# A change to a kernel

A Trainium2 kernel in raw Bass. Each change is traced through the code before it is run; then its result is given, and at the end why.

## The inputs

From the reference program:

~~~python
kernel_name = 'mk_early_fusion_d1_tok_img768_r4_b605f3'
~~~

The reference program's inputs, by name, type and shape:

~~~text
x: float32 [32, 3, 96, 96]
txt: float32 [32, 128, 192]
L0_tok_ln_gamma: float32 [3840]
L0_tok_ln_beta: float32 [3840]
L0_tok_W: float32 [192, 3840]
L0_tok_b: float32 [192]
L0_attn_w_key: float32 [512, 192]
L0_attn_w_value: float32 [512, 192]
L0_attn_w_query: float32 [512, 192]
L0_attn_w_gate: float32 [8, 192]
L0_attn_w_out: float32 [192, 512]
L0_ffn_norm_w: float32 [192]
L0_ffn_router_w: float32 [8, 192]
L0_ffn_gate_w: float32 [8, 384, 192]
L0_ffn_up_w: float32 [8, 384, 192]
L0_ffn_down_w: float32 [8, 192, 384]
~~~

## The kernel

This version passes the check below. Parts that the changes do not touch are left out, as marked.

~~~python
import itertools
from contextlib import ExitStack
import concourse.bass as bass
from concourse import mybir
ALU = mybir.AluOpType
ACT = mybir.ActivationFunctionType
AX = mybir.AxisListType
F32 = mybir.dt.float32
F32R = mybir.dt.float32r
BF16 = mybir.dt.bfloat16
I32 = mybir.dt.int32
U32 = mybir.dt.uint32
P = 128
# ... lines 14 to 17 left out
NPATCH = GRID * GRID
# ... lines 19 to 21 left out
SEQ = 164
TQ = 4
TILES = SEQ // TQ
PTILES = NPATCH // TQ
CHUNK = 16
HEAD_S = 3 * CHUNK
CT_TILES = CHUNK // TQ
CHUNKS = -(-SEQ // CHUNK)
# ... lines 30 to 32 left out
NE = 8
DE = 384
FC = DE // P
REGION = TILES * P + P
SLOTS = TILES * 2 + NE - 1
TAB = SLOTS + 2
# ... lines 39 to 45 left out
C_MASK = C_TOK + TILES
C_EXP = C_MASK + CHUNK
C_SLOT = C_EXP + NE
C_DEST = C_SLOT + TAB
C_PAD = C_DEST + TILES
# ... lines 51 to 53 left out
C_ALL = C_PICK + CHUNK
# ... lines 55 to 57 left out
Q_STAT = Q_GB + 2 * WCOLS
Q_ALL = Q_STAT + 24
EARLY = (0, 1, 2, 5, 6)
LATE = (3, 4, 7, 8)
DROW = D + 3
TOKENS = B * SEQ
# ... lines 64 to 70 stand in the diff
UNITS = DOWN_UNITS + 3 * NE
RING = 3
PATCH_BANK = (0, 1, 5, 6)
# ... lines 74 to 80 stand in the diff
        self.eng, self.sem, self.base, self.n = eng, sem, 0, 0
    def mark(self, ins):
        self.n += 1
        return ins.then_inc(self.sem, 1)
    def wait(self):
        self.eng.wait_ge(self.sem, self.base + self.n)
    def wait_apart(self):
        self.wait()
        self.eng.nop(nofuse=True)
    def link(self, ins):
        self.mark(ins)
        self.wait()
def build(nc, pixels, bands, text, W, bias, attn_w, par, norm_w, router_w, gu_w, down_w, consts, out):
    with ExitStack() as ctx:
# ... lines 95 to 104 left out
        def sb(name, shape, dt=F32):
            n = 4 if dt != BF16 else 2
            for s in shape[1:]:
                n *= s
            return at(name, shape, dt, room(n))
        def sem(name):
            return ctx.enter_context(nc.semaphore(name))
        r_w = room(NE * 3 * 2 * DE * 4 + NE * FC * 2 * D * 4)
        r_hres = room(TILES * D * 4)
# ... lines 114 to 143 left out
        hres = at("hres", [P, TILES * D], F32, r_hres)
# ... lines 145 to 147 left out
        xfd = [at(f"xf{p}", [P, CT_TILES, DROW], F32, r_gh + 9280 + 3136 * p) for p in range(XBUF)]
# ... lines 149 to 155 left out
        ysb = [at(f"ysb{i}", [P, D], F32, (r_ffn + 16384 if i < 2 else r_gh + 6144 - 1536) + 768 * i) for i in range(DEPTH)]
        ylo = [at(f"ylo{i}", [P, D], F32, r_ffn + 17920 + 768 * i) for i in range(2)]
        yall = at("yall", [P, TILES * 2 * D], F32, r_w)
        yall4 = yall[:].rearrange("p (k n d) -> p k n d", k=2, d=D)
        r_fix = top[0]
        top[0] = r_gh
        tab = sb("tab", [P, 2, TAB], I32)
        slotf = sb("slotf", [P, 3, TAB])
# ... lines 164 to 169 stand in the diff
        assert top[0] <= r_gh + 6144
        top[0] = r_fix
        cst = sb("cst", [P, C_ALL])
        ident = sb("ident", [P, P])
        ltri = sb("ltri", [P, P], BF16)
        onesb = sb("onesb", [P, P], BF16)
# ... lines 176 to 193 left out
        mvt = sb("mvt", [P, TILES, 2])
        lt = sb("lt", [P, 6, TILES])
# ... lines 196 to 206 left out
        idxf = sb("idxf", [P, TILES * 2])
        lowx = sb("lowx", [P, TILES])
        rankf = sb("rankf", [P, TILES * 2])
# ... lines 210 to 212 left out
        selw = at("selw", [P, (PTILES + 2) * (NPATCH + TQ)], F32, r_xT0)
        selw3 = selw[:].rearrange("p (t s) -> p t s", s=NPATCH + TQ)[:, :, 0:TQ]
        selb = at("selb", [P, PTILES + 2, TQ], F32, r_xT0 + 4 * (PTILES + 2) * (NPATCH + TQ))
        zrow = sb("zrow", [P, DROW])
        oh = sb("oh", [P, 64])
        ohm = sb("ohm", [P, 64])
# ... lines 219 to 221 left out
        posu = [sb(f"posu{p}", [P, 8], U32) for p in range(XBUF)]
        dnow = [sb(f"dnow{i}", [P, 1], U32) for i in range(2)]
        xs = [sb(f"xs{i}", [P, 2 * P + 3]) for i in range(2)]
        xs += [at(f"xs{i}", [P, 2 * P + 3], F32, r_ffn + 19456 + 1056 * (i - 2)) for i in range(2, DEPTH)]
        prow = xs[0][0:NPATCH, 0:D]
        disp = nc.dram_tensor("disp", [(NE + 1) * REGION, DROW], F32, kind="Internal").ap()
# ... lines 228 to 242 left out
        s_pool = sem("pool_steps")
# ... lines 244 to 261 left out
        s_sc, s_sm = sem("scores_mm"), sem("scores_masked")
        s_rt, s_rows = sem("rows_mm"), sem("rows_out")
        s_o, s_h2, s_z, s_nu, s_ns, s_st0 = (sem(n) for n in (
            "attn_mm", "h2_ready", "router_sums", "state_mm", "state_ready", "state_zeroed"))
        s_v2, s_sd2, s_s2, s_xf = sem("var2"), sem("std2"), sem("rstd2"), sem("xf_ready")
        s_e, s_pf, s_pos, s_upd = (sem(n) for n in ("onehots", "prefix_mm", "positions", "residual_ready"))
# ... lines 268 to 273 stand in the diff
            "xsT_mm", "xsT_high", "xsT_low", "gate_up_mm", "silu", "hidden"))
        s_ht, s_hth, s_htl, s_dn, s_y = (sem(n) for n in (
            "hiddenT_mm", "hiddenT_high", "hiddenT_low", "down_mm", "y_ready"))
        s_ylo = sem("down_low_out")
        s_exp, s_w, s_dest, s_dnow = (sem(n) for n in (
            "softmax_exp", "weights_ready", "result_rows", "result_rows_copied"))
        s_yg = [sem(f"results_in{i}") for i in range(len(LOADS) - 1)]
        s_fin, s_wts, s_scaled, s_out = sem("final_ready"), sem("softmax_ready"), sem("results_scaled"), [sem("out_stored_sp"), sem("out_stored_act")]
        y_rows = ydram[0:2 * TOKENS, :].rearrange("(p n k) d -> p n k d", n=TILES, k=2)
# ... lines 283 to 289 left out
        def pipeline(eng, step, parts, ahead, peel=0):
            first, last = -max(ahead), SLOTS - 1 - min(ahead)
            lo = -min(ahead) + (-min(ahead)) % 2 + peel
            n = (SLOTS - max(ahead) - lo) // DEPTH
            def there(k):
                return "".join(p for p, a in zip(parts, ahead) if 0 <= k + a < SLOTS)
            for k in range(first, lo):
                step(k, k % DEPTH, there(k))
            with eng.Fori(0, n) as i:
                for b in range(DEPTH):
                    step(DEPTH * i + (lo + b), (lo + b) % DEPTH)
            for k in range(lo + DEPTH * n, last + 1):
                step(k, k % DEPTH, there(k))
# ... lines 303 to 309 left out
        def nt(c):
            return min(CT_TILES, TILES - CT_TILES * c)
        def scattered(c):
            return 32 * (c // XBUF)
# ... lines 314 to 324 left out
        def store_group(eng, side, t):
            n = min(GROUP, TILES - t)
# ... lines 327 to 331 left out
        def _(sp):
            def weights_in(i):
                a, b = WPIECE[i], WPIECE[i + 1]
                sp.dma_start(wraw[:, a:b, :], W[:, a:b, :]).then_inc(s_wraw[i], 16)
            def pixels_in(i, rows, cols):
                sp.dma_start(imgT[:, rows, cols], pixels[:, rows, cols]).then_inc(s_img[i], 16)
            sp.dma_start(qpar[:], par).then_inc(s_par, 16)
# ... lines 339 to 345 left out
            for i in range(2):
                sp.dma_start(band[i][:], bands[:, i]).then_inc(s_band[i], 16)
            pixels_in(3, slice(0, 4), 3)
            pixels_in(4, slice(4, 6), slice(0, 4))
            sp.dma_start(hres3[:, PTILES:TILES, :], text).then_inc(s_txt, 16)
            sp.wait_ge(s_wprep, 4)
            sp.wait_ge(s_prod, WCOLS)
            for q in range(TQ):
                sp.dma_start(x0[32 * q:32 * q + 32, :], text[32 * q]).then_inc(s_x0, 16)
            for i in range(2):
                sp.wait_ge(s_sq, 12 + 9 * i)
                sp.dma_start(band[i][:], bands[:, 2 + i]).then_inc(s_band[2 + i], 16)
                if i == 0:
                    pixels_in(5, slice(6, 8), slice(0, 4))
                    sp.dma_start(aw[:], attn_w).then_inc(s_attw, 16)
            sp.wait_ge(s_sq, 30)
            sp.wait_ge(s_pat, PTILES)
            sp.dma_start(wd4[:, :, 1, :].bitcast(F32), down_w).then_inc(s_rawd, 16)
            for e in range(NE):
                sp.dma_start(wa5[:, e, 1].bitcast(F32), gu_w[0:P, e]).then_inc(s_rawm[e], 16)
            sp.wait_ge(s_kv, 4 * NH)
            for r in range(2 * NE):
                if r >= RING:
                    sp.wait_ge(s_lo, DOWN_UNITS + 3 * ((r - RING) // 2) + (r - RING) % 2 + 2)
                for half in range(2):
# ... lines 371 to 399 stand in the diff
            for g in range(len(LOWER) - 1):
                load_lower(sp, g)
            for b in range(2):
                sp.wait_ge(s_ys[b], 16 * ((SLOTS + 1 - b) // 2))
            for g in range(0, len(LOADS) - 1, 2):
                load_results(sp, g)
            for t in range(0, TILES, GROUP):
                store_group(sp, 0, t)
            for side in range(2):
                sp.wait_ge(s_out[side], 16 * 2 * -(-TILES // GROUP))
        @block.scalar
        def _(act):
            act.dma_start(cst[:], consts).then_inc(s_cst, 16)
# ... lines 413 to 444 left out
            def std_text(g):
                act.wait_ge(s_v1, g + 1)
                nc.scalar.activation(of_group(std1, g), of_group(mvt[:, :, 1], g), ACT.Sqrt,
                                     bias=cst[:, C_EPS:C_EPS + 1]).then_inc(s_sd1, 1)
# ... lines 449 to 453 left out
            for p in range(9):
# ... lines 455 to 463 left out
                if p == 2:
                    act.wait_ge(s_v0, 1)
                    nc.scalar.activation(sx[:, 0:1], mv0[:, 1:2], ACT.Sqrt, bias=cst[:, C_EPS:C_EPS + 1]).then_inc(s_sd0, 1)
# ... lines 467 to 496 left out
            def xT_out(c, half):
# ... lines 498 to 500 left out
                w = P * min(2, nt(c) - 2 * half)
# ... lines 502 to 520 left out
            def std2(c):
# ... lines 522 to 524 left out
                nc.scalar.activation(sq[:, 1, 0:nt(c)], v, ACT.Sqrt, scale=1.0 + RMS_EPS,
                                     bias=cst[:, C_EPS + 1:C_EPS + 2]).then_inc(s_sd2, 1)
            def norm2(c):
                act.wait_ge(s_s2, c + 1)
                n, x = nt(c), c % XBUF
                if c >= XBUF:
                    for j in range(n):
                        act.wait_ge(s_scat[x][j], scattered(c))
                nc.scalar.copy(xfd[x][:, 0:n, D + 1:DROW],
                               cst[:, C_DEST + 4 * c:C_DEST + 4 * c + n].unsqueeze(2).to_broadcast([P, n, 2]))
                nc.scalar.copy(xfd[x][:, 0:n, D], lowx[:, 4 * c:4 * c + n])
                for j in range(n):
                    nc.scalar.activation(xfd[c % XBUF][:, j, 0:D], hres3[:, 4 * c + j, :], ACT.Identity,
                                         scale=rs[:, c, 1, j:j + 1], bias=bb[:, c, 1, j:j + 1]).then_inc(s_xf, 1)
            def add_norm2(c):
                for j in range(nt(c)):
# ... lines 541 to 562 left out
            for c in range(CHUNKS):
# ... lines 564 to 569 left out
                if c != 1 and c + 1 < CHUNKS and nt(c + 1) > 2:
# ... lines 571 to 589 left out
            nc.scalar.activation(top8[:, 0:8 * TILES], top8[:, 0:8 * TILES], ACT.Exp).then_inc(s_exp, 1)
            nc.scalar.preload_act_table_set("silu_and_others")
            def step(k, r, parts="xsht"):
# ... lines 593 to 602 left out
                if "t" in parts:
                    o = 1 - b
                    act.wait_ge(s_dn, k)
                    if not isinstance(k, int) or k > 2:
                        act.wait_ge(s_y, k - 2)
                    nc.scalar.copy(ylo[o][:], bank[6 + o][:, D:2 * D]).then_inc(s_ylo, 1)
            pipeline(act, step, "xsht", (2, 1, 0, -1), peel=2)
            for b in range(2):
                act.wait_ge(s_ys[b], 16 * ((SLOTS + 1 - b) // 2))
            for g in range(1, len(LOADS) - 1, 2):
                load_results(act, g)
            act.wait_ge(s_wts, 1)
            for g in range(len(LOADS) - 1):
                act.wait_ge(s_yg[g], 16)
                for n in range(LOADS[g], LOADS[g + 1]):
                    nc.scalar.activation(yall4[:, 1, n, :], yall4[:, 1, n, :], ACT.Copy,
                                         scale=wts[:, 2 * n + 1:2 * n + 2]).then_inc(s_scaled, 1)
                if g > 4:
                    store_group(act, 1, GROUP * (g - 5))
            for t in range(GROUP * (len(LOADS) - 6), TILES, GROUP):
                store_group(act, 1, t)
        @block.gpsimd
        def _(pool):
            pool.memset(onesf[:], 1.0).then_inc(s_pool, 1)
            pool.memset(ident[:], 0.0).then_inc(s_pool, 1)
            pool.memset(onesb[:], 1.0).then_inc(s_pool, 1)
            pool.memset(ltri[:], 1.0).then_inc(s_pool, 1)
            pool.memset(selw[:], 0.0).then_inc(s_pool, 1)
            pool.wait_ge(s_pool, 5)
            pool.affine_select(out=ident[:], in_=ident[:], compare_op=ALU.not_equal, fill=1.0, base=0,
# ... lines 633 to 635 left out
            def behind_tensor(i, j):
                if i == CHUNKS:
                    return
                if j == 1:
                    pool.wait_ge(s_o, 2 * i + 1)
                elif j == 2 and nt(i) > 2:
# ... lines 642 to 659 stand in the diff
                    pool.wait_ge(s_ys[b], 8 * (k - b))
                pool.wait_ge(s_y, k + 1)
                pool.tensor_copy(dnow[b][:], dest[:, bass.ds(k, 1)]).then_inc(s_dnow, 1)
                pool.wait_ge(s_dnow, k + 1)
                pool.nop(nofuse=True)
                pool.indirect_dma_start(ydram, bass.IndirectOffsetOnAxis(ap=dnow[b][:], axis=0),
                                        ysb[r][:], None).then_inc(s_ys[b], 16)
            for k in range(DEPTH):
                store(k, k)
            with pool.Fori(0, SLOTS // DEPTH - 1) as i:
                for b in range(DEPTH):
                    store(DEPTH * i + DEPTH + b, b)
            for k in range(SLOTS - SLOTS % DEPTH, SLOTS):
                store(k, k % DEPTH)
        @block.tensor
        def _(pe):
# ... lines 676 to 728 left out
            def turn(c, half):
                tiles = range(4 * c + 2 * half, 4 * c + min(nt(c), 2 * half + 2))
# ... lines 731 to 758 left out
            def pick(t):
                return pe.matmul(bank[2][0:NPATCH, 0:D], selw[:, NPATCH * t:NPATCH * t + NPATCH], hres3[:, t, :],
# ... lines 761 to 768 left out
            pe.matmul(bank[2][0:NPATCH, 0:D].rearrange("p (m d) -> p m d", m=2),
                      selb[:, 0:PTILES, :].rearrange("p t q -> p (t q)"),
                      onesf[:, 0:DH].unsqueeze(1).to_broadcast([P, 2, DH]), start=False, stop=True).then_inc(s_pick, 1)
# ... lines 772 to 804 left out
            def scores(c):
                w = P * nt(c)
                pe.wait_ge(s_xT, 2 * c + (nt(c) + 1) // 2)
# ... lines 808 to 812 left out
            def past(c, j):
# ... lines 814 to 819 left out
            def ranks(c):
                pe.wait_ge(s_e, c + 1)
                o = bank[6][:, RK:RK + NE * nt(c)]
                pe.matmul(o, ltri[:], eb[:, :, 1:1 + nt(c)], start=True, stop=False)
                pe.matmul(o, onesb[:], ecs[:, :, 0:nt(c)], start=False, stop=True).then_inc(s_pf, 1)
# ... lines 825 to 837 left out
            for c in range(CHUNKS):
# ... lines 839 to 844 left out
                if c >= 2:
                    pe.wait_ge(s_pos, c - 1)
                past(c, 0)
# ... lines 848 to 851 left out
                if nt(c) > 2:
                    past(c, 1)
                    last = present(c, 1)
                last.then_inc(s_o, 1)
                if c + 1 < CHUNKS and nt(c + 1) > 2:
                    turn(c + 1, 1)
                if nt(c) > 2:
                    if c:
                        pe.wait_ge(s_pos, c)
                    past(c, 2)
                    present(c, 2)
                    past(c, 3)
# ... lines 864 to 870 left out
            pe.wait_ge(s_pos, CHUNKS - 1)
            ranks(CHUNKS - 1)
            pe.wait_ge(s_pos, CHUNKS)
            pe.matmul(bank[6][:, RK + 64:RK + 64 + NE], onesb[:], ecs[:, :, nt(CHUNKS - 1)], start=True, stop=True
                      ).then_inc(s_cread, 1)
            pe.wait_ge(s_lo, UNITS)
            pe.wait_ge(s_tab, 1)
            gate_reg = [pe.alloc_register(f"gate_expert{b}") for b in range(2)]
            down_reg = [pe.alloc_register(f"down_expert{b}") for b in range(2)]
            for b in range(2):
                pe.reg_load(gate_reg[b], tab[0:1, 1, b:b + 1])
# ... lines 882 to 887 stand in the diff
                    if not isinstance(k, int) or k >= -1:
                        pe.wait_ge(s_xlo, k + 2)
                    for m in range(2):
                        ins = pe.transpose(bank[5][:, P * m:P * m + P], xs[x][:, P * m:P * m + P], ident[:])
                    ins.then_inc(s_xst, 1)
                if "g" in parts:
                    o = 1 - b
                    e = pe.snap(gate_reg[o], min_val=0, max_val=NE - 1)
                    pe.wait_ge(s_xlo, k + 2)
                    for which in range(2):
                        high, low, rest = (wa[:, bass.ds(e * (6 * DE) + 2 * DE * r + DE * which, DE)] for r in range(3))
# ... lines 899 to 905 left out
                if "h" in parts:
                    pe.wait_ge(s_hh, k + 1)
                    if not isinstance(k, int) or k >= 1:
# ... lines 909 to 912 left out
                if "t" in parts:
                    o = 1 - b
                    e = pe.snap(down_reg[o], min_val=0, max_val=NE - 1)
                    pe.wait_ge(s_htl, k)
                    for c in range(FC):
                        both = bass.ds(e * (FC * 2 * D) + c * 2 * D, 2 * D)
                        high = bass.ds(e * (FC * 2 * D) + c * 2 * D, D)
                        pe.matmul(bank[6 + o][:, 0:2 * D], hth[o][:, P * c:P * c + P], wd[:, both],
                                  start=(c == 0), stop=False)
                        ins = pe.matmul(bank[6 + o][:, 0:D], htl[o][:, P * c:P * c + P], wd[:, high],
                                        start=False, stop=(c == FC - 1))
                    ins.then_inc(s_dn, 1)
                if "g" in parts:
                    pe.reg_mov(down_reg[1 - b], gate_reg[1 - b])
                    if not isinstance(k, int) or k + 3 < TAB:
                        pe.reg_load(gate_reg[1 - b], tab[0:1, 1, bass.ds(k + 3, 1)])
            pipeline(pe, step, "xght", (2, 1, 0, -1))
        @block.vector
        def _(v):
            st = Steps(v, s_dve)
            v.wait_ge(s_par, 16)
            st.mark(v.tensor_copy(wcT[:, :, D:D + 1], qpar[:, Q_STAT:Q_ALL].unsqueeze(2)))
            for dr in range(-1, 3):
                v.wait_ge(s_wraw[dr + 1], 16)
                k, w = 6 * (dr + 1), wcol(dr)
                ins = v.tensor_tensor(wcT[:, k:k + 6, 0:D], wraw[:, w:w + 6, :],
                                      gb[:, w:w + 6, 0].unsqueeze(2).to_broadcast([P, 6, D]), ALU.mult)
                if dr in (0, 1):
                    st.link(ins)
                    for s in range(2):
                        a = 64 * (1 - s)
                        for c in range(CH):
                            dst = wcT[a:a + 64, k + 3 * s + c, 0:D]
                            ins = v.scalar_tensor_tensor(out=dst, in0=wraw[a:a + 64, w + 6 + c, :],
                                                         scalar=gb[a:a + 64, w + 6 + c, 0:1], in1=dst,
                                                         op0=ALU.mult, op1=ALU.add)
                            if s == 0 or c < CH - 1:
                                st.mark(ins)
                    st.wait()
                ins.then_inc(s_wprep, 1)
            v.wait_ge(s_wprep, 4)
            def halve(dst, a, n):
                ins = v.tensor_tensor(dst, a[:, 0:n, 0:D], a[:, n:2 * n, 0:D], ALU.add)
# ... lines 956 to 960 left out
            v.tensor_tensor(red[:, 0, :], tree[:, 0, :], tree[:, 2, :], ALU.add).then_inc(s_red, 1)
# ... lines 962 to 965 left out
            st.link(v.tensor_tensor(prod[:, 0:2, :], prod[:, 0:2, :], prod[:, 2:15:4, :][:, 0:2, :], ALU.add))
            st.link(v.tensor_tensor(prod[:, 0, :], prod[:, 0, :], prod[:, 1, :], ALU.add))
            st.link(v.tensor_tensor(red[:, 1, :], prod[:, 0, :], prod[:, 14, :], ALU.add))
            v.wait_ge(s_bias, 16)
            v.tensor_tensor(red[0:1, 1, :], red[0:1, 1, :], biasr[:], ALU.add).then_inc(s_red, 1)
            v.memset(zrow[:], 0.0).then_inc(s_zrow, 1)
            v.wait_ge(s_rw8, 32)
            st.link(v.tensor_tensor(rw8[:], rw8[:], nw8[:], ALU.mult))
            st.link(v.tensor_reduce(rwm[:], rw8[:], AX.X, ALU.add))
            st.link(v.tensor_scalar(rwm[:], rwm[:], 1.0 / D, None, ALU.mult))
            v.tensor_scalar(rw8[:], rw8[:], rwm[:], None, ALU.subtract).then_inc(s_router, 1)
            st.mark(v.memset(eb[:], 0.0))
            st.link(v.memset(smask[:], 1.0))
            st.mark(v.memset(smask[:, :, 0:1], 0.0))
            st.mark(v.memset(top8[:], 0.0))
            st.mark(v.memset(rs[:], 1.0))
            st.mark(v.memset(mv0[:], 1.0))
            st.mark(v.memset(mvt[:, 3:5, :], 1.0))
            for i in range(2):
                st.mark(v.memset(nst[i][:], 0.0))
            st.mark(v.memset(ecs[:], 0.0))
            v.memset(x0T[:], 0.0).then_inc(s_zpad, 1)
            st.wait()
            v.wait_ge(s_spread, 2)
            st.mark(v.tensor_copy(scb[:].rearrange("p k d -> p (k d)"), bank[4][:, 0:2 * D]))
            router = bank[7][0:DH, 0:2 * NE].rearrange("p (m e) -> p m e", m=2)
            for i in range(2):
                st.mark(v.tensor_copy(nst[i][:, :, XC:AC], router))
# ... lines 994 to 996 left out
            st.link(v.tensor_copy(zrow[:, D + 1:DROW], cst[:, C_PAD:C_PAD + 2]))
            mean, var, q = (sd2[:, 25 + k:26 + k] for k in range(3))
            def patch_out(p):
# ... lines 1000 to 1002 left out
                st.link(v.tensor_reduce(var, sc[:, j, 3 * i + 1:3 * i + 5], AX.X, ALU.add))
                st.link(v.tensor_scalar(var, var, 1.0 / PFEAT, LN_EPS, ALU.mult, ALU.add))
                v.wait_ge(s_pat, p + 1)
                st.link(v.tensor_scalar(mean, acc[:, D:D + 1], -1.0 / PFEAT, None, ALU.mult))
                st.link(v.tensor_tensor(q, mean, mean, ALU.mult))
                v.tensor_tensor(sd2[:, 16 + p:17 + p], var, q, ALU.subtract).then_inc(s_pv, 1)
                t = tmp[p % 2]
                v.scalar_tensor_tensor(out=t[:], in0=sumwb, scalar=mean, in1=acc[:, 0:D],
                                       op0=ALU.mult, op1=ALU.add).then_inc(s_patout, 1)
            def patch_norm(p):
# ... lines 1013 to 1016 left out
                st.link(v.reciprocal(inv, sd2[:, p:p + 1]))
                for q4 in range(4):
                    tt = GRID * (3 * (q4 // 2) + i) + 3 * (q4 % 2) + j
                    a, o = 32 * q4, 32 * (tt % TQ)
                    ins = v.scalar_tensor_tensor(out=hres3[o:o + 32, tt // TQ, :], in0=t[a:a + 32, :],
                                                 scalar=inv[a:a + 32, :], in1=constb[a:a + 32, :],
                                                 op0=ALU.mult, op1=ALU.add)
                ins.then_inc(s_ptok, 1)
            def bn1(tiles, at):
                for t in tiles:
                    st.mark(v.bn_stats(stats[:, t - at, :], hres3[:, t, :]))
# ... lines 1028 to 1035 left out
            def scale1(g):
                v.wait_ge(s_sd1, g + 1)
                std, inv, den, a, b, decayed, tok = (of_group(x, g) for x in (
                    std1, rstd1, den1, a1, b1, aD, cst[:, C_TOK:C_TOK + TILES]))
                st.wait()
                st.link(v.reciprocal(inv, std))
# ... lines 1042 to 1044 left out
                else:
# ... lines 1046 to 1054 left out
                    v.tensor_tensor(of_group(selb, g), sel.to_broadcast(shape),
                                    b.unsqueeze(g - 2).to_broadcast(shape), ALU.mult).then_inc(s_rsel, 1)
                v.tensor_scalar(a, inv, 1.0, None, ALU.add).then_inc(s_r1, 1)
# ... lines 1058 to 1060 left out
            for p in range(9):
# ... lines 1062 to 1079 left out
                if p == 3:
# ... lines 1081 to 1083 left out
                    v.tensor_scalar(x0n[:], x0[:], mv0[:, 0:1], sx[:, 2:3], ALU.subtract, ALU.mult).then_inc(s_x0n, 1)
# ... lines 1085 to 1088 left out
                if p == 4:
# ... lines 1090 to 1092 left out
                    v.tensor_tensor(wq, wq, wqm[:].unsqueeze(2).to_broadcast([P, 4, D]), ALU.subtract).then_inc(s_wqc, 1)
# ... lines 1094 to 1100 left out
            for t in (3, 4, 8):
                st.mark(v.bn_stats(stats[:, t, :], hres3[:, t, :]))
# ... lines 1103 to 1122 left out
            st.link(v.tensor_tensor(gpick[:], bank[3][:, 0:SPAD].rearrange("p (c s) -> p c s", s=CHUNK),
                                    cst[:, C_PICK:C_PICK + CHUNK].unsqueeze(1).to_broadcast([P, CHUNKS, CHUNK]), ALU.mult))
            v.tensor_reduce(gsum[:], gpick[:], AX.X, ALU.add).then_inc(s_gs, 1)
# ... lines 1126 to 1128 left out
            v.tensor_tensor(kgate[:], kgate[:], cst[:, C_KEY:C_KEY + CHUNKS], ALU.mult).then_inc(s_kgr, 1)
# ... lines 1130 to 1135 left out
            st.wait()
            def mask(c):
                w = P * nt(c)
                v.wait_ge(s_sc, c + 1)
                v.tensor_tensor(sm[:, 0:w].rearrange("p (t b) -> p t b", b=B),
                                bank[0][:, 0:w].rearrange("p (t b) -> p t b", b=B),
                                cst[:, C_MASK:C_MASK + TQ * nt(c)].unsqueeze(2).to_broadcast([P, TQ * nt(c), B]),
                                ALU.mult).then_inc(s_sm, 1)
            def residual(c):
                for j in range(nt(c)):
# ... lines 1146 to 1148 left out
                    v.scalar_tensor_tensor(out=hres3[:, n, :], in0=pair4[:, j // 2, j % 2, 0:D], scalar=aD[:, n:n + 1],
                                           in1=hres3[:, n, :], op0=ALU.mult, op1=ALU.add).then_inc(s_h2, 1)
            def sums(c):
                a, b = -(-nt(c) // 2), min(2, nt(c))
                zz = z[:, 0:nt(c), :].rearrange("p (k j) e -> p k j e", k=a)
                st.link(v.tensor_tensor(zz, pair4[:, 0:a, 0:b, D:XC],
                                        aD[:, 4 * c:4 * c + nt(c)].rearrange("p (k j) -> p k j", k=a).unsqueeze(3)
                                        .to_broadcast([P, a, b, NE]), ALU.mult))
                v.tensor_tensor(zz, pair4[:, 0:a, 0:b, XC:AC], zz, ALU.add).then_inc(s_z, 1)
            def stats_2(c):
                v.wait_ge(s_h2, 4 * c + nt(c))
                for j in range(nt(c)):
                    st.mark(v.bn_stats(stats2[:, j, :], hres3[:, 4 * c + j, :]))
                st.wait_apart()
                for j in range(nt(c)):
                    ins = v.bn_aggr(mv2[:, j, :], stats2[:, j, :])
                ins.then_inc(s_v2, 1)
            def picks(c):
                n = nt(c)
                v.wait_ge(s_z, c + 1)
                if c:
                    st.mark(v.tensor_copy(eb[:, :, 0], ecs[:, :, 4]))
                v.nop(nofuse=True)
                t8 = top8[:, 32 * c:32 * c + 8 * n].rearrange("p (j e) -> p j e", e=8)
                for j in range(n):
                    st.mark(v.max(t8[:, j, :], z[:, j, :]))
                st.wait_apart()
                for j in range(n):
                    st.mark(v.max_index(i8[:, j, :], t8[:, j, :], z[:, j, :]))
                st.wait()
                fi = idxf[:, 8 * c:8 * c + 2 * n]
                fi2 = fi.rearrange("p (j k) -> p j k", k=2)
                st.link(v.tensor_copy(fi2, i8[:, 0:n, 0:2]))
                st.mark(v.tensor_tensor(lowx[:, 4 * c:4 * c + n], fi2[:, :, 0], fi2[:, :, 1], ALU.min))
                ohv = oh[:, 0:16 * n]
                st.link(v.tensor_tensor(ohv.rearrange("p (a e) -> p a e", e=NE),
                                        cst[:, C_EXP:C_EXP + NE].unsqueeze(1).to_broadcast([P, 2 * n, NE]),
                                        fi.unsqueeze(2).to_broadcast([P, 2 * n, NE]), ALU.is_equal))
                o4 = ohv.rearrange("p (j k e) -> p j k e", k=2, e=NE)
                st.link(v.tensor_tensor(eb[:, :, 1:1 + n].rearrange("p e j -> p j e"), o4[:, :, 0, :], o4[:, :, 1, :], ALU.add))
                v.tensor_tensor_scan(ecs[:].rearrange("p e j -> p (e j)"), smask[:].rearrange("p e j -> p (e j)"),
                                     eb[:].rearrange("p e j -> p (e j)"), 0.0, ALU.mult, ALU.add).then_inc(s_e, 1)
                v.wait_ge(s_e, c + 1)
            def places(c):
                n, x = nt(c), c % XBUF
                v.wait_ge(s_pf, c + 1)
                fi = idxf[:, 8 * c:8 * c + 2 * n]
                rk = rankf[:, 8 * c:8 * c + 2 * n]
                st.link(v.tensor_tensor(ohm[:, 0:16 * n].rearrange("p (j k e) -> p j k e", k=2, e=NE),
                                        oh[:, 0:16 * n].rearrange("p (j k e) -> p j k e", k=2, e=NE),
                                        bank[6][:, RK:RK + NE * n].rearrange("p (e j) -> p j e", e=NE).unsqueeze(2)
                                        .to_broadcast([P, n, 2, NE]), ALU.mult))
                st.link(v.tensor_reduce(rk, ohm[:, 0:16 * n].rearrange("p (a e) -> p a e", e=NE), AX.X, ALU.add))
# ... lines 1202 to 1209 stand in the diff
                st.link(v.reciprocal(rs[:, c, :, 0:n], sq[:, :, 0:n]))
                st.mark(v.tensor_scalar(a2[:, c, 0:n], rs[:, c, 0, 0:n], 1.0, None, ALU.add))
                v.scalar_tensor_tensor(out=bb[:, c, :, 0:n], in0=mv2[:, 0:n, 0].unsqueeze(1).to_broadcast([P, 2, n]),
                                       scalar=-1.0, in1=rs[:, c, :, 0:n], op0=ALU.mult, op1=ALU.mult).then_inc(s_s2, 1)
                v.wait_ge(s_s2, c + 1)
            def low(n):
                v.wait_ge(s_hi, n + 1)
                if unit(n) is None:
                    raw = wd4[:, 6 * n:6 * n + 6, 1, :]
                    ins = v.tensor_tensor(raw, raw.bitcast(F32), wd4[:, 6 * n:6 * n + 6, 0, :].bitcast(F32), ALU.subtract)
                else:
                    e, k = unit(n)
                    if k == 0:
                        raw = wa5[:, e, 1]
                        ins = v.scalar_tensor_tensor(out=raw, in0=raw.bitcast(F32), scalar=nwab[:, 0:1],
                                                     in1=wa5[:, e, 0].bitcast(F32), op0=ALU.mult, op1=ALU.subtract)
                    else:
                        both = wa5[64:P, e, 2, k - 1, :]
                        ins = v.scalar_tensor_tensor(out=both, in0=ring[(2 * e + k - 1) % RING][64:P, :], scalar=nwab[64:P, 1:2],
                                                     in1=both.bitcast(F32), op0=ALU.mult, op1=ALU.subtract)
                ins.then_inc(s_lo, 1)
            mask(0)
            for c in range(CHUNKS):
# ... lines 1233 to 1245 left out
                    scale2(c)
                if c == 1:
                    for n in turn_units(2):
                        low(n)
                for n in turn_units(2 * c + 1):
                    low(n)
# ... lines 1252 to 1258 stand in the diff
            st.wait()
# ... lines 1260 to 1305 stand in the diff
                    x = (r + 2) % DEPTH
                    v.wait_ge(s_xst, k + 3)
                    v.scalar_tensor_tensor(out=dest[:, bass.ds(k + 2, 1)], in0=xs[x][:, 2 * P:2 * P + 1],
                                           scalar=slotf[:, 0, bass.ds(k + 2, 1)],
                                           in1=xs[x][:, 2 * P + 1 + b:2 * P + 2 + b],
                                           op0=ALU.not_equal, op1=ALU.add).then_inc(s_dest, 1)
                    v.wait_ge(s_xh, k + 3)
                    v.tensor_tensor(xl[b][:], bank[5][:, 0:2 * P], xh[b][:].bitcast(F32), ALU.subtract).then_inc(s_xlo, 1)
                if "g" in parts:
                    o = 1 - b
                    v.wait_ge(s_sg, k + 2)
                    v.tensor_tensor(hh[o][:], sg[o][:], bank[2 * o + 1][:, 0:DE], ALU.mult).then_inc(s_hh, 1)
                if "h" in parts:
                    v.wait_ge(s_hth, k + 1)
                    v.tensor_tensor(htl[b][:], bank[4][:, 0:DE], hth[b][:].bitcast(F32), ALU.subtract).then_inc(s_htl, 1)
                if "t" in parts:
                    o = 1 - b
                    v.wait_ge(s_ylo, k)
# ... lines 1324 to 1330 stand in the diff
                for n in range(LOWER[g], LOWER[g + 1]):
                    st.mark(v.scalar_tensor_tensor(out=hres3[:, n, :], in0=yall4[:, 0, n, :], scalar=wts[:, 2 * n:2 * n + 1],
                                                   in1=hres3[:, n, :], op0=ALU.mult, op1=ALU.add))
            st.wait()
            for g in range(len(LOADS) - 1):
                a, b = LOADS[g], LOADS[g + 1]
                v.wait_ge(s_scaled, b)
                v.tensor_tensor(hres3[:, a:b, :], hres3[:, a:b, :], yall4[:, 1, a:b, :], ALU.add).then_inc(s_fin, b - a)
# ... lines 1339 to 1341 left out
def shape_constants():
# ... lines 1343 to 1345 left out
    step = p % CHUNK
    for k in range(CHUNKS):
        c[:, C_KEY + k] = WRITE * DECAY ** (-1.0 - (CHUNK * k + step))
    for n in range(TILES):
        c[:, C_TOK + n] = DECAY ** (TQ * n + p // B)
    c[:, C_MASK:C_MASK + CHUNK] = step[:, None] < np.arange(CHUNK)[None]
    c[:, C_EXP:C_EXP + NE] = np.arange(NE)
    c[:, C_SLOT:C_SLOT + TAB] = np.arange(TAB)
    c[:, C_DEST:C_DEST + TILES] = 2 * (np.arange(TILES)[None] + TILES * p[:, None])
# ... lines 1355 to 1357 left out
    c[:, C_PICK:C_PICK + CHUNK] = step[:, None] == np.arange(CHUNK)[None]
# ... lines 1359 to 1361 left out
def lay_out(inputs):
# ... lines 1363 to 1370 left out
    def pieces(f):
        g = f.reshape(-1, 16, 16, PARTS * CH)
        cols = []
        for dr in range(-1, 3):
# ... lines 1375 to 1379 left out
            if dr in (0, 1):
                for c in range(CH):
                    cols.append(np.roll(g[:, 8 * dr:8 * dr + 8, :, c], 8, axis=2))
# ... lines 1383 to 1389 left out
    small[:DH, Q_GATE:Q_NORM] = np.repeat(inputs["L0_attn_w_gate"].reshape(4, 2, D).transpose(1, 0, 2).reshape(NH, D).T.reshape(2, DH, NH), CHUNK, axis=2
# ... lines 1391 to 1399 left out
    return {
        "pixels": quads.reshape(P, CH, 8, 8, 4, 16).transpose(5, 3, 2, 4, 1, 0).reshape(P, 8, 4, CH, P),
        "bands": quads.reshape(P, CH, 4, 16, 64).transpose(0, 2, 1, 3, 4),
        "text": txt.reshape(B, TILES - PTILES, TQ, D).transpose(2, 0, 1, 3).reshape(P, TILES - PTILES, D),
# ... lines 1404 to 1428 left out
~~~

## The check

Each version is built for the chip and then run in the instruction-level simulator with its race detector on. The run must end, and the outputs must be finite and agree with the reference within bounds. A version can fail by a data race, a semaphore race, a deadlock, NaN or inf, wrong values, a read of memory that it has not written, or a refusal by the build. The simulator fills memory that was never written with NaN and refuses most reads of bytes that still belong to an earlier tile.

## Change 1, to the kernel above

~~~diff
--- before.py
+++ after.py
@@ -64,7 +64,11 @@
 GROUP = 4
 LOADS = (0, 1, 2, 4, 8, 12, 16, 20, 24, 28, 32, 36, 40, 41)
 LOWER = (0, 7, 14, 21, 28, 35, 41)
+XBUF = 3
 DEPTH = 4
+UPPER_LATE = range(CHUNKS - XBUF, CHUNKS)
+GUARDED = 8
+POOL_SETUP = 5
 XC = D + NE
 AC = XC + NE
 DOWN_UNITS = 4
@@ -74,7 +78,6 @@
 PROJ_BANK = (4, 7, 2, 3)
 LN_GROUPS = (range(9, 17), range(17, 25), range(25, 33), range(33, 41), EARLY, LATE)
 NORMED = tuple(t for g in LN_GROUPS for t in g)
-XBUF = 3
 TURNS = 2 * CHUNKS
 class Steps:
     def __init__(self, eng, sem):
@@ -164,6 +167,7 @@
         tabf = sb("tabf", [P, TAB, NE])
         ct = sb("ct", [P, 8, NE])
         cti = sb("cti", [P, 2, NE], I32)
+        guard = sb("guard", [P, GUARDED], I32)
         wts = sb("wts", [P, TILES * 2])
         esum = sb("esum", [P, TILES])
         dest = sb("dest", [P, SLOTS], U32)
@@ -268,6 +272,7 @@
         s_scat = [[sem(f"scattered{p}_{j}") for j in range(4)] for p in range(XBUF)]
         s_hi, s_lo, s_cnt = sem("expert_high"), sem("expert_low"), sem("counts_ready")
         s_cread, s_tab, s_zf = sem("counts_mm"), sem("table"), sem("tail_zeroed")
+        s_upper = sem("late_uppers_scattered")
         s_xs = [sem(f"xs_in{i}") for i in range(DEPTH)]
         s_ys = [sem(f"y_stored{i}") for i in range(2)]
         s_xst, s_xh, s_xlo, s_gu, s_sg, s_hh = (sem(n) for n in (
@@ -371,29 +376,34 @@
                     sp.dma_start(ring[r % RING][64 * half:64 * half + 64, :], gu_w[P:D, r // 2, r % 2]).then_inc(s_rawr[r % RING], 16)
             sp.dma_start(disp[NE * REGION:NE * REGION + P, :], zrow[:]).then_inc(s_zf, 16)
             sp.wait_ge(s_cnt, 1)
+            ends = [sp.value_load(cti[0:1, 1, e:e + 1], min_val=0, max_val=TILES * P) for e in range(NE)]
             for e in range(NE):
-                n = sp.value_load(cti[0:1, 1, e:e + 1], min_val=0, max_val=TILES * P)
-                sp.dma_start(disp[bass.ds(n + e * REGION, P), :], zrow[:]).then_inc(s_zf, 16)
-            sp.wait_ge(s_zf, 16 * (NE + 1))
+                sp.dma_start(disp[bass.ds(ends[e] + e * REGION, P), :], zrow[:]).then_inc(s_zf, 16)
             sp.wait_ge(s_tab, 1)
             for p in range(XBUF):
                 for j in range(4):
                     n = len([c for c in range(p, CHUNKS, XBUF) if 4 * c + j < TILES])
-                    sp.wait_ge(s_scat[p][j], 32 * n)
-            def load_slot(s, b, first=False):
+                    late = [c for c in UPPER_LATE if c % XBUF == p and 4 * c + j < TILES]
+                    sp.wait_ge(s_scat[p][j], 32 * n - 16 * len(late))
+            def load_slot(s, b, first=False, guarded=False):
                 if not first:
                     sp.wait_ge(s_xst, s + 1 - DEPTH)
                     sp.wait_ge(s_dest, s + 1 - DEPTH)
+                if guarded:
+                    sp.wait_ge(s_pool, sp.value_load(guard[0:1, s:s + 1], min_val=POOL_SETUP, max_val=POOL_SETUP + 1))
                 row = sp.value_load(tab[0:1, 0, bass.ds(s, 1)], min_val=0, max_val=NE * REGION)
                 sp.dma_start(xs[b][:, 0:D], disp[bass.ds(row, P), 0:D]).then_inc(s_xs[b], 16)
                 sp.dma_start(xs[b][:, D:2 * P + 3], disp[bass.ds(row, P), D1:DROW]).then_inc(s_xs[b], 16)
-            for s in range(DEPTH):
-                load_slot(s, s, True)
-            with sp.Fori(0, SLOTS // DEPTH - 1) as i:
+            for s in range(GUARDED):
+                load_slot(s, s % DEPTH, s < DEPTH, True)
+            sp.wait_ge(s_pool, POOL_SETUP + 1)
+            sp.wait_ge(s_tab, 2)
+            with sp.Fori(0, (SLOTS - GUARDED) // DEPTH) as i:
                 for b in range(DEPTH):
-                    load_slot(DEPTH * i + DEPTH + b, b)
-            for s in range(SLOTS - SLOTS % DEPTH, SLOTS):
+                    load_slot(DEPTH * i + GUARDED + b, (GUARDED + b) % DEPTH)
+            for s in range(SLOTS - (SLOTS - GUARDED) % DEPTH, SLOTS):
                 load_slot(s, s % DEPTH)
+            sp.wait_ge(s_wts, 1)
             stored = [sp.value_load(cti[0:1, 0, b:b + 1], min_val=16, max_val=16 * ((SLOTS + 1) // 2)) for b in range(2)]
             for b in range(2):
                 sp.wait_ge(s_ys[b], stored[b])
@@ -642,18 +652,26 @@
                     pool.wait_ge(s_o, 2 * i + 2)
                 elif j == 3 and i + 1 < CHUNKS:
                     pool.wait_ge(s_sc, i + 2)
-            def scatter(c):
+            def scatter(c, j, k, done):
+                pool.indirect_dma_start(disp, bass.IndirectOffsetOnAxis(
+                    ap=posu[c % XBUF][:, 2 * j + k:2 * j + k + 1], axis=0), xfd[c % XBUF][:, j, :], None
+                    ).then_inc(done, 16)
+            for c in range(CHUNKS):
                 pool.wait_ge(s_pos, c + 1)
                 for j in range(nt(c)):
                     pool.wait_ge(s_xf, 4 * c + j + 1)
                     behind_tensor(c + 1, j)
                     pool.nop(nofuse=True)
-                    for k in range(2):
-                        pool.indirect_dma_start(disp, bass.IndirectOffsetOnAxis(
-                            ap=posu[c % XBUF][:, 2 * j + k:2 * j + k + 1], axis=0), xfd[c % XBUF][:, j, :], None
-                            ).then_inc(s_scat[c % XBUF][j], 16)
-            for c in range(CHUNKS):
-                scatter(c)
+                    scatter(c, j, 0, s_scat[c % XBUF][j])
+                    if c not in UPPER_LATE:
+                        scatter(c, j, 1, s_scat[c % XBUF][j])
+            for c in UPPER_LATE:
+                for j in range(nt(c)):
+                    scatter(c, j, 1, s_upper)
+            pool.wait_ge(s_upper, 16 * sum(nt(c) for c in UPPER_LATE))
+            pool.wait_ge(s_zf, 16 * (NE + 1))
+            pool.nop(nofuse=True)
+            pool.memset(selw[:, 0:1], 0.0).then_inc(s_pool, 1)
             def store(k, r):
                 b = r % 2
                 if not isinstance(k, int) or k >= 2:
@@ -882,6 +900,8 @@
                 pe.reg_load(down_reg[b], tab[0:1, 1, b:b + 1])
             def step(k, r, parts="xght"):
                 b = r % 2
+                if isinstance(k, int) and k == 1:
+                    pe.wait_ge(s_tab, 2)
                 if "x" in parts:
                     x = (r + 2) % DEPTH
                     pe.wait_ge(s_xs[x], 8 * (k + 2 - x) + 32)
@@ -1202,8 +1222,15 @@
                 if c >= XBUF:
                     for j in range(n):
                         v.wait_ge(s_scat[x][j], scattered(c))
-                v.scalar_tensor_tensor(out=posu[x][:, 0:2 * n], in0=fi, scalar=float(REGION), in1=rk,
-                                       op0=ALU.mult, op1=ALU.add).then_inc(s_pos, 1)
+                if c not in UPPER_LATE:
+                    v.scalar_tensor_tensor(out=posu[x][:, 0:2 * n], in0=fi, scalar=float(REGION), in1=rk,
+                                           op0=ALU.mult, op1=ALU.add).then_inc(s_pos, 1)
+                else:
+                    st.link(v.scalar_tensor_tensor(out=ohm[:, 0:2 * n], in0=fi, scalar=float(REGION), in1=rk,
+                                                   op0=ALU.mult, op1=ALU.add))
+                    of_k = [ohm[:, k:2 * n:2] for k in range(2)]
+                    st.mark(v.tensor_tensor(posu[x][:, 0:2 * n:2], of_k[0], of_k[1], ALU.min))
+                    v.tensor_tensor(posu[x][:, 1:2 * n:2], of_k[0], of_k[1], ALU.max).then_inc(s_pos, 1)
             def scale2(c):
                 n = nt(c)
                 v.wait_ge(s_sd2, c + 1)
@@ -1252,7 +1279,7 @@
                 if c > 1:
                     scale2(c)
             v.wait_ge(s_cread, 1)
-            cnt, til, cum, fst, one = (ct[:, k, :] for k in range(5))
+            cnt, til, cum, gap, one = (ct[:, k, :] for k in range(5))
             st.mark(v.memset(one, 1.0))
             st.mark(v.tensor_scalar(cnt, bank[6][:, RK + 64:RK + 64 + NE], float(P - 1), None, ALU.add))
             v.tensor_copy(cti[:, 1, :], bank[6][:, RK + 64:RK + 64 + NE]).then_inc(s_cnt, 1)
@@ -1260,46 +1287,68 @@
             st.link(v.tensor_copy(cti[:, 0, :], cnt))
             st.link(v.tensor_scalar(cti[:, 0, :], cti[:, 0, :], 7, None, ALU.arith_shift_right))
             st.link(v.tensor_copy(til, cti[:, 0, :]))
+            st.mark(v.tensor_scalar(gap, til, -float(P), float(REGION), ALU.mult, ALU.add))
             st.link(v.tensor_tensor_scan(cum, one, til, 0.0, ALU.mult, ALU.add))
-            for b in range(2):
-                st.link(v.tensor_scalar(cti[:, 0, b:b + 1], cum[:, NE - 2:NE - 1], float(1 - b), None, ALU.add))
-            for op, n in ((ALU.arith_shift_right, 1), (ALU.logical_shift_left, 4)):
-                st.link(v.tensor_scalar(cti[:, 0, 0:2], cti[:, 0, 0:2], n, None, op))
-            sl = cst[:, C_SLOT:C_SLOT + TAB]
-            past = tabf[:]
-            st.link(v.tensor_tensor(past, sl.unsqueeze(2).to_broadcast([P, TAB, NE]),
-                                    cum.unsqueeze(1).to_broadcast([P, TAB, NE]), ALU.is_ge))
-            st.link(v.tensor_reduce(slotf[:, 0, :], past, AX.X, ALU.add))
-            st.link(v.tensor_tensor(past, past, til.unsqueeze(1).to_broadcast([P, TAB, NE]), ALU.mult))
-            st.link(v.tensor_reduce(slotf[:, 1, :], past, AX.X, ALU.add))
-            st.link(v.tensor_tensor(slotf[:, 1, :], sl, slotf[:, 1, :], ALU.subtract))
-            st.link(v.tensor_scalar(slotf[:, 2, :], slotf[:, 0, :], float(REGION // P), None, ALU.mult))
-            st.link(v.tensor_tensor(slotf[:, 1, :], slotf[:, 1, :], slotf[:, 2, :], ALU.add))
-            st.link(v.tensor_scalar(slotf[:, 1, :], slotf[:, 1, :], float(P), float(NE * REGION), ALU.mult, ALU.min))
-            st.link(v.tensor_scalar(slotf[:, 0, :], slotf[:, 0, :], float(NE - 1), None, ALU.min))
-            st.mark(v.tensor_copy(tab[:, 0, :], slotf[:, 1, :]))
-            v.tensor_copy(tab[:, 1, :], slotf[:, 0, :]).then_inc(s_tab, 1)
-            st.wait()
+            def experts(a, b):
+                past, n = tabf[:, a:b], b - a
+                st.link(v.tensor_tensor(past, cst[:, C_SLOT + a:C_SLOT + b].unsqueeze(2).to_broadcast([P, n, NE]),
+                                        cum.unsqueeze(1).to_broadcast([P, n, NE]), ALU.is_ge))
+                st.link(v.tensor_reduce(slotf[:, 0, a:b], past, AX.X, ALU.add))
+            def rows_of(a, b):
+                past, n = tabf[:, a:b], b - a
+                st.link(v.tensor_tensor(past, past, gap.unsqueeze(1).to_broadcast([P, n, NE]), ALU.mult))
+                st.mark(v.tensor_scalar(slotf[:, 0, a:b], slotf[:, 0, a:b], float(NE - 1), None, ALU.min))
+                st.link(v.tensor_reduce(slotf[:, 1, a:b], past, AX.X, ALU.add))
+                st.mark(v.tensor_copy(tab[:, 1, a:b], slotf[:, 0, a:b]))
+                st.link(v.scalar_tensor_tensor(out=slotf[:, 1, a:b], in0=cst[:, C_SLOT + a:C_SLOT + b], scalar=float(P),
+                                               in1=slotf[:, 1, a:b], op0=ALU.mult, op1=ALU.add))
+                return v.tensor_scalar(tab[:, 0, a:b], slotf[:, 1, a:b], float(NE * REGION), None, ALU.min)
+            st.mark(v.tensor_scalar(guard[:], cst[:, C_SLOT + 1:C_SLOT + 1 + GUARDED], cum[:, 0:1], float(POOL_SETUP),
+                                    ALU.is_ge, ALU.add))
+            experts(0, GUARDED)
+            rows_of(0, GUARDED).then_inc(s_tab, 1)
+            v.wait_ge(s_tab, 1)
             t4 = top8[:].rearrange("p (c j e) -> p c j e", j=4, e=8)
             t3 = top8[:, 0:8 * TILES].rearrange("p (n e) -> p n e", e=8)
             st.link(v.tensor_tensor(t4, t4, rs[:, :, 1, :].unsqueeze(3).to_broadcast([P, CHUNKS, 4, 8]), ALU.mult))
             st.link(v.tensor_copy(esum[:], t3[:, :, 0]))
             v.tensor_tensor(t3, t3, esum[:].unsqueeze(2).to_broadcast([P, TILES, 8]), ALU.subtract).then_inc(s_w, 1)
-            v.wait_ge(s_exp, 1)
-            st.link(v.tensor_reduce(esum[:], t3, AX.X, ALU.add))
-            st.link(v.reciprocal(esum[:], esum[:]))
-            st.mark(v.tensor_tensor(t3[:, :, 0:2], t3[:, :, 0:2],
-                                    esum[:].unsqueeze(2).to_broadcast([P, TILES, 2]), ALU.mult))
-            first = idxf[:].rearrange("p (n k) -> p n k", k=2)[:, :, 0]
-            st.link(v.tensor_tensor(t3[:, :, 2], first, lowx[:], ALU.is_equal))
-            st.link(v.tensor_tensor(t3[:, :, 3], first, lowx[:], ALU.not_equal))
-            st.mark(v.tensor_tensor(t3[:, :, 4:6], t3[:, :, 2:4], t3[:, :, 0:2], ALU.mult))
-            for k in range(2):
-                st.link(v.tensor_tensor(t3[:, :, 6 + k], t3[:, :, 3 - k], t3[:, :, k], ALU.mult))
-            w2 = wts[:].rearrange("p (n k) -> p n k", k=2)
-            st.mark(v.tensor_tensor(w2[:, :, 0], t3[:, :, 4], t3[:, :, 5], ALU.add))
-            v.tensor_tensor(w2[:, :, 1], t3[:, :, 6], t3[:, :, 7], ALU.add).then_inc(s_wts, 1)
-            v.wait_ge(s_wts, 1)
+            MID, FAR = (GUARDED, 36), (36, TAB)
+            experts(*MID)
+            st.mark(rows_of(*MID))
+            def between(k):
+                if k == 0:
+                    experts(*FAR)
+                if k == 1:
+                    rows_of(*FAR).then_inc(s_tab, 1)
+                    v.wait_ge(s_tab, 2)
+                if k == 2:
+                    v.wait_ge(s_exp, 1)
+                    st.link(v.tensor_reduce(esum[:], t3, AX.X, ALU.add))
+                    st.mark(v.reciprocal(esum[:], esum[:]))
+                if k == 3:
+                    st.wait()
+                    st.mark(v.tensor_tensor(t3[:, :, 0:2], t3[:, :, 0:2],
+                                            esum[:].unsqueeze(2).to_broadcast([P, TILES, 2]), ALU.mult))
+                    first = idxf[:].rearrange("p (n k) -> p n k", k=2)[:, :, 0]
+                    st.link(v.tensor_tensor(t3[:, :, 2], first, lowx[:], ALU.is_equal))
+                    st.mark(v.tensor_tensor(t3[:, :, 3], first, lowx[:], ALU.not_equal))
+                if k == 4:
+                    st.wait()
+                    st.mark(v.tensor_tensor(t3[:, :, 4:6], t3[:, :, 2:4], t3[:, :, 0:2], ALU.mult))
+                    for i in range(2):
+                        st.mark(v.tensor_tensor(t3[:, :, 6 + i], t3[:, :, 3 - i], t3[:, :, i], ALU.mult))
+                if k == 5:
+                    st.wait()
+                    w2 = wts[:].rearrange("p (n k) -> p n k", k=2)
+                    st.mark(v.tensor_tensor(w2[:, :, 0], t3[:, :, 4], t3[:, :, 5], ALU.add))
+                    st.mark(v.tensor_tensor(w2[:, :, 1], t3[:, :, 6], t3[:, :, 7], ALU.add))
+                if k == 6:
+                    for i in range(2):
+                        st.link(v.tensor_scalar(cti[:, 0, i:i + 1], cum[:, NE - 2:NE - 1], float(1 - i), None, ALU.add))
+                    st.link(v.tensor_scalar(cti[:, 0, 0:2], cti[:, 0, 0:2], 1, None, ALU.arith_shift_right))
+                    v.tensor_scalar(cti[:, 0, 0:2], cti[:, 0, 0:2], 4, None, ALU.logical_shift_left).then_inc(s_wts, 1)
+                    v.wait_ge(s_wts, 1)
             def step(k, r, parts="xght"):
                 b = r % 2
                 if "x" in parts:
@@ -1324,7 +1373,9 @@
                     if not isinstance(k, int) or k > DEPTH:
                         v.wait_ge(s_ys[o], 8 * (k - 1 - o) + 16 - 8 * DEPTH)
                     v.tensor_tensor(ysb[(r + DEPTH - 1) % DEPTH][:], bank[6 + o][:, 0:D], ylo[o][:], ALU.add).then_inc(s_y, 1)
-            pipeline(v, step, "xght", (2, 1, 0, -1), peel=4)
+                if isinstance(k, int) and 0 <= k <= 6:
+                    between(k)
+            pipeline(v, step, "xght", (2, 1, 0, -1), peel=6)
             v.wait_ge(s_upd, TILES)
             for g in range(len(LOWER) - 1):
                 v.wait_ge(s_yl[g], 32)
~~~

### Trace

1. The diff, hunk by hunk.
 - Constants: `XBUF` moves up; `UPPER_LATE` is range(8, 11), `GUARDED` 8, `POOL_SETUP` 5.
 - `guard`, [P, 8] I32, joins the block at `r_gh`; the semaphore `s_upper` is new.
 - SP: `ends` is loaded first, the wait on `s_zf` leaves, `s_scat` targets shrink, slots 0 to 7 wait on `s_pool` by register, then `s_pool` 6, `s_tab` 2, a shorter loop, and `s_wts` before `stored`.
 - Pool: upper scatters of chunks 8 to 10 move behind the rest, then waits on `s_upper` and `s_zf` and a memset of `selw[:, 0:1]`.
 - PE: step k = 1 waits for `s_tab` 2.
 - Vector: `places` orders the two rows of late chunks with min and max through `ohm`.
 - Vector: the table is built in pieces 0:8, 8:36, 36:91, with the last piece and the softmax spread over `between(0)` to `between(6)`; peel goes from 4 to 6.

2. Space under `assert top[0] <= r_gh + 6144`. Bytes per partition: tab 728, slotf 1092, tabf 2912, ct 256, cti 64, guard 32, wts 328, esum 164, dest 356. The total is 5932. Rounded to 32 bytes each: 736 + 1120 + 2912 + 256 + 64 + 32 + 352 + 192 + 384 = 6048. The spacing of 1056 for a 1036-byte `xs` fits rounding to 32. The body of `room` is left out; with that rounding the assert holds with 96 bytes spare.

3. Counts of `s_scat`. For p = 2 the chunks are 2, 5, 8, so 3 * 32 - 16 = 80, and the Pool issues 2 + 2 + 1 DMAs, which is 80. For p = 0 (0, 3, 6, 9) it is 112 against 7 DMAs. For p = 1, j = 0 (1, 4, 7, 10) it is 112; for j = 1 to 3 no late chunk has that tile, so 96. `scattered(8)` = 64, `scattered(9)` = 96 and `scattered(10)` = 96 need only chunks that still scatter twice. `s_upper` gets 4 + 4 + 1 = 9 increments of 16, and the wait is for 144. All agree.

4. Are the late rows right? `ohm[:, 0:2n]` holds expert * 5376 + rank in pairs. Ranks stay below 5376, so min is the lower expert's row and max the higher's. `st.link` precedes both reads, and `ohm` was already consumed by a linked reduce. Both scatters send the same `xfd` row, which carries `lowx` and both result rows, so exchanging k is harmless. The last reads of `xfd` in chunks 8, 9, 10 use buffers 2, 0, 1, which no later chunk refills.

5. Can an early load read rows not yet scattered? `guard` is ((s + 1) >= cum0) + 5. An upper row never belongs to expert 0. A slot with s + 1 < cum0 is a full tile of expert 0, whose lower rows are covered by `s_scat`. The last tile of expert 0, which holds the zero tail, gets 6, and the Pool's sixth increment follows `pool.wait_ge(s_zf, 16 * (NE + 1))`, 144 from nine DMAs. The rest of the Pool's setup at lines 633 to 635 is left out, so whether it adds to `s_pool` is not printed. Likewise the other users of `r_xT0` at the time of the memset are not printed.

6. Table arithmetic. `gap` = 5376 - 128 * til. Summed over passed experts and added to 128 * s it gives e * 5376 + 128 * (s - earlier tiles), capped at 8 * 5376. For s at or beyond the total, the sum is at least the cap. `experts` and `rows_of` link each dependent pair, and `slotf[:, 0]` is clipped only in `rows_of`, with a link before the copy into `tab`. The result matches the removed formula.

7. The SP slots: 0 to 7 read `tab[0, 0:8]` and `guard`, both written before `s_tab` 1. The loop makes 81 // 4 = 20 trips, slots 8 to 87, and the tail is slot 88. Before the loop SP needs `s_tab` 2, but it has by then issued slots 0 to 7 as their buffers free up.

8. Who waits for `s_tab` 2, and what must happen before it is given? There are two increments: `rows_of(0, GUARDED).then_inc(s_tab, 1)` before the pipeline, and `rows_of(*FAR).then_inc(s_tab, 1)` in `between(1)`. The latter is called by `if isinstance(k, int) and 0 <= k <= 6: between(k)`, at the end of Vector's step, after the x, g, h and t parts.

9. Vector by hand. `ahead` is (2, 1, 0, -1), so the first k is -2, and with peel 6 lo is 1 + 1 + 6 = 8; steps -2 to 7 are unrolled.
 - k = -2: x waits `s_xst` 1. k = -1: `s_xst` 2. k = 0: `s_xst` 3, then `between(0)`.
 - k = 1: 0 <= 3 < 89, so x is in parts, and its first wait is `v.wait_ge(s_xst, k + 3)`, that is 4.
 Only after that can `between(1)` run.

10. PE by hand. Peel is 0, so lo is 2 and steps -2 to 1 are unrolled with integer k. Each x part ends in `ins.then_inc(s_xst, 1)`. Step -2 brings `s_xst` to 1, step -1 to 2, step 0 to 3. Step 1 begins with `pe.wait_ge(s_tab, 2)`, which stands above `if "x" in parts:`. The transposes of slot 3, which would bring `s_xst` to 4, come after it.

11. Does anything break the circle? Vector at k = 1 stands at `s_xst` 4 with `s_tab` at 1. PE at k = 1 stands at `s_tab` 2 with `s_xst` at 3. No other printed line increments either: the table for 8:36 is only marked, on `s_dve`. Both engines run their streams in program order, and the overview in the Trainium skill says that engines have separate instruction streams and meet only through semaphores. So Vector cannot reach `between(1)` and PE cannot reach the transposes. SP then stalls too: slot 7 needs `s_xst` 4, and Pool's `store` runs out of `s_y`. The hang does not depend on the data or on timing.

12. Remaining places, briefly. The softmax pieces wait through `st` before use; `s_wts` follows the `cti[:, 0]` shifts, and SP now waits for it before `stored`. The `s_exp` wait in `between(2)` has ACT's Exp issued before ACT's own steps, so it adds no cycle.

13. Weighing. The possible overlaps at `selw` and the unseen `s_pool` setup are open, but rest on lines left out. The cycle between PE's `pe.wait_ge(s_tab, 2)` and Vector's `v.wait_ge(s_xst, k + 3)` at k = 1 is certain on every schedule. The forecast is a deadlock at the fourth slot.

Verdict before the run: it deadlocks (chance of passing: 3 in 100).

### Result

The version deadlocked.

~~~text
DeadlockException: Deadlock detected!
simulate(): machine quiescent with 28 timeline(s) still parked — deadlock:
  core 0 I-1441: parked on SemWait { wait: SyncWait { sync_type: semaphore, id: 220, ant_name: Some("xsT_mm"), wait_mode: sem_ge_imm, wait_value: Some(4), wait_reg: None }, receive_overhead_ns: 8 }
  core 0 I-2050: parked on SemWait { wait: SyncWait { sync_type: semaphore, id: 230, ant_name: Some("y_ready"), wait_mode: sem_ge_imm, wait_value: Some(1), wait_reg: None }, receive_overhead_ns: 35 }
  core 0 I-3154: parked on SemWait { wait: SyncWait { sync_type: semaphore, id: 211, ant_name: Some("table"), wait_mode: sem_ge_imm, wait_value: Some(2), wait_reg: None }, receive_overhead_ns: 12 }
[cut]
~~~

## Trying a fix

Steps 8 to 11 found it: Vector is parked on `xsT_mm` 4 and PE on `table` 2; the cut message adds `y_ready` 1, Pool's `store`. PE must finish step 1 before waiting, yet wait before its loop, whose `reg_load` first needs entry 8 at k = 5.

~~~diff
--- before.py
+++ after.py
@@ -901,6 +901,4 @@
             def step(k, r, parts="xght"):
                 b = r % 2
-                if isinstance(k, int) and k == 1:
-                    pe.wait_ge(s_tab, 2)
                 if "x" in parts:
                     x = (r + 2) % DEPTH
@@ -947,4 +945,6 @@
                     if not isinstance(k, int) or k + 3 < TAB:
                         pe.reg_load(gate_reg[1 - b], tab[0:1, 1, bass.ds(k + 3, 1)])
+                if isinstance(k, int) and k == 1:
+                    pe.wait_ge(s_tab, 2)
             pipeline(pe, step, "xght", (2, 1, 0, -1))
         @block.vector
~~~

Besides SP's two loads of slot 3 (`s_xs[3]` 32), PE step 1 needs `s_xlo` 3, `s_hh` 2 and `s_htl` 1, all from Vector step 0, so it finishes and lets Vector reach `between(1)`. Its `reg_load` takes entry 4, inside the first piece. SP's own wait for `s_tab` 2 needs only `s_xst` 4 and `s_dest` 4 before it. The left-out `s_pool` setup remains the main risk, since the deadlock could have hidden a fault there. Chance of passing: 77 in 100.

The patched version passed the check.

The run confirms that the cycle is gone; no chip ran it. The patch cures the fault and keeps the split table; PE still waits for all of it before k = 2. The printed `xsT_mm` line is likely not Vector's: I-1441 is below Pool's I-2050 and PE's I-3154, so it is likely SP's slot 7 or, by a guess at left-out lines, ACT. By the code Vector stands at the same value at k = 1, but the lines shown do not name it. "needs only" is false: SP also waits for `s_pool` 6 and `s_tab` 1.

## Why change 1 failed

The case turns on one rule: a wait must not stand before the instruction that the producer of the awaited value needs first. Each engine runs its own stream and meets the others only at semaphores, by the Trainium skill's overview, so a chip would hang too (not run). Before the change `s_tab` was raised once, before Vector's pipeline, and PE had no such wait in its steps.

The trace in hindsight. The forecast was right, by the true cause. Steps 8 to 11 decided it and hold: lo = 8 for Vector and lo = 2 for PE, with `s_xst` at 3 after PE's step 0 and `s_tab` at 1. One detail of step 4 is loose: the row does not carry both result rows, but the same `C_DEST` value in both columns, and `ALU.not_equal` adds the 1 for the higher expert. That exchanging k is harmless still holds.

The sum of 6048 under the assumed rounding, the `s_scat` targets 80, 112 and 96, the 144 for `s_upper` and the 20 trips all recount correctly.

Step 5 left open the Pool setup in left-out lines and other users of the `selw` bytes; step 2 rested on the unseen `room`. The patched version keeps those lines, so the simulator's check accepts them. That settles nothing about the chip. No second fault showed.

To carry over. When a producer's work is moved into the steps of a software pipeline, write down for that step which semaphore values it waits for first, and check that the consumer's new wait does not stand before the instruction that supplies them.
